# Slot-release waits for the Pool-issued source-row gathers into the four-deep `gring` ring

A Trainium2 kernel in raw Bass, reviewed for correctness before it was run.

## The reference

~~~python
import numpy as np
import jax
import jax.numpy as jnp
def _softmax(x, axis=-1):
    return jax.nn.softmax(x, axis=axis)
def _gelu(x):
    return jax.nn.gelu(x, approximate=True)
def _silu(x):
    return jax.nn.silu(x)
def _sigmoid(x):
    return jax.nn.sigmoid(x)
def _layernorm(x, axis=-1, eps=1e-05):
    m = jnp.mean(x, axis=axis, keepdims=True)
    v = jnp.var(x, axis=axis, keepdims=True)
    return (x - m) / jnp.sqrt(v + eps)
def _scatter_add(tgt, idx, src, axis=0):
    return tgt.at[idx].add(src)
def _segment_sum(src, seg, n):
    return jax.ops.segment_sum(src, seg, n)
kernel_name = 'mk_gnn_resnorm_d2_gnn_r32_619fd0'
def setup_inputs(seed: int=0):
    np.random.seed(seed)
    _w = jnp.asarray
    def _rec_inputs():
        import jax
        import jax.numpy as jnp
        _gk = jax.random.key(seed)
        x = -0.000202 + 1 * jax.random.normal(jax.random.fold_in(_gk, 1), (3125, 128), jnp.float32)
        src = jax.random.randint(jax.random.fold_in(_gk, 2), (100000,), 0, 3125, jnp.int32)
        dst = jax.random.randint(jax.random.fold_in(_gk, 3), (100000,), 0, 3125, jnp.int32)
        _o = jnp.argsort(dst, stable=True)
        src = src[_o]
        dst = dst[_o]
        edge_weight = jax.random.uniform(jax.random.fold_in(_gk, 13), (100000,), jnp.float32, 0.0, 1)
        return (x, src, dst, edge_weight)
    x, src, dst, edge_weight = _rec_inputs()
    def _L0_gnn_setup():
        import jax, jax.numpy as jnp
        import numpy as np
        N_NODES = 50000
        N_EDGES = 25000
        HID = 128
        key = jax.random.key(seed)
        ks = jax.random.split(key, 10)
        s_msg = 1.0 / np.sqrt(2 * HID + 1)
        s_u1 = 1.0 / np.sqrt(2 * HID)
        s_u2 = 1.0 / np.sqrt(HID)
        return {'z': jax.random.normal(ks[0], (N_NODES, HID), dtype=jnp.float32), 'edge_weight': jax.random.uniform(ks[1], (N_EDGES,), dtype=jnp.float32), 'edge_src': jax.random.randint(ks[2], (N_EDGES,), 0, N_NODES), 'edge_dst': jax.random.randint(ks[3], (N_EDGES,), 0, N_NODES), 'Wm': jax.random.normal(ks[4], (2 * HID + 1, HID), dtype=jnp.float32) * s_msg, 'bm': jax.random.normal(ks[5], (HID,), dtype=jnp.float32) * s_msg, 'W1': jax.random.normal(ks[6], (2 * HID, HID), dtype=jnp.float32) * s_u1, 'b1': jax.random.normal(ks[7], (HID,), dtype=jnp.float32) * s_u1, 'W2': jax.random.normal(ks[8], (HID, HID), dtype=jnp.float32) * s_u2, 'b2': jax.random.normal(ks[9], (HID,), dtype=jnp.float32) * s_u2}
    _L0_gnn_all = _L0_gnn_setup()
    _L0_gnn_in = {k: v for k, v in _L0_gnn_all.items() if k in ('Wm', 'bm', 'W1', 'b1', 'W2', 'b2')}
    del _L0_gnn_all
    def _L1_gnn_setup():
        import jax, jax.numpy as jnp
        import numpy as np
        N_NODES = 50000
        N_EDGES = 25000
        IN_CH, HID_CH, OUT_CH = (128, 256, 128)
        def _glorot(key, shape):
            fan_in, fan_out = (shape[1], shape[0])
            lim = float(np.sqrt(6.0 / (fan_in + fan_out)))
            return jax.random.uniform(key, shape, jnp.float32, -lim, lim)
        def _sage_conv(x, src, dst, Wl, bl, Wr, n_nodes):
            msg = x[src]
            agg = jax.ops.segment_sum(msg, dst, num_segments=n_nodes)
            deg = jax.ops.segment_sum(jnp.ones((src.shape[0],), x.dtype), dst, num_segments=n_nodes)
            mean = agg / jnp.maximum(deg, 1.0)[:, None]
            return mean @ Wl.T + bl + x @ Wr.T
        key = jax.random.key(seed)
        ks = jax.random.split(key, 8)
        x = jax.random.normal(ks[0], (N_NODES, IN_CH), jnp.float32)
        edge_index = jax.random.randint(ks[1], (2, N_EDGES), 0, N_NODES, jnp.int64)
        return {'x': x, 'edge_index': edge_index, 'W1l': _glorot(ks[2], (HID_CH, IN_CH)), 'b1l': jnp.zeros((HID_CH,), jnp.float32), 'W1r': _glorot(ks[3], (HID_CH, IN_CH)), 'W2l': _glorot(ks[4], (OUT_CH, HID_CH)), 'b2l': jnp.zeros((OUT_CH,), jnp.float32), 'W2r': _glorot(ks[5], (OUT_CH, HID_CH))}
    _L1_gnn_all = _L1_gnn_setup()
    _L1_gnn_in = {k: v for k, v in _L1_gnn_all.items() if k in ('W1l', 'b1l', 'W1r', 'W2l', 'b2l', 'W2r')}
    del _L1_gnn_all
    return {'x': x, 'src': src, 'dst': dst, 'edge_weight': edge_weight, 'L0_gnn_Wm': _L0_gnn_in['Wm'], 'L0_gnn_bm': _L0_gnn_in['bm'], 'L0_gnn_W1': _L0_gnn_in['W1'], 'L0_gnn_b1': _L0_gnn_in['b1'], 'L0_gnn_W2': _L0_gnn_in['W2'], 'L0_gnn_b2': _L0_gnn_in['b2'], 'L1_gnn_W1l': _L1_gnn_in['W1l'], 'L1_gnn_b1l': _L1_gnn_in['b1l'], 'L1_gnn_W1r': _L1_gnn_in['W1r'], 'L1_gnn_W2l': _L1_gnn_in['W2l'], 'L1_gnn_b2l': _L1_gnn_in['b2l'], 'L1_gnn_W2r': _L1_gnn_in['W2r']}
def reference(x, src, dst, edge_weight, L0_gnn_Wm, L0_gnn_bm, L0_gnn_W1, L0_gnn_b1, L0_gnn_W2, L0_gnn_b2, L1_gnn_W1l, L1_gnn_b1l, L1_gnn_W1r, L1_gnn_W2l, L1_gnn_b2l, L1_gnn_W2r):
    import jax
    import jax.numpy as jnp
    def _L0_gnn_ref(z, edge_weight, edge_src, edge_dst, Wm, bm, W1, b1, W2, b2):
        import jax, jax.numpy as jnp
        import numpy as np
        N_NODES = 50000
        N_EDGES = 25000
        HID = 128
        n, H = z.shape
        Wd, Ws, ww = (Wm[:H], Wm[H:2 * H], Wm[2 * H])
        msgs = z[edge_dst] @ Wd + z[edge_src] @ Ws + edge_weight[:, None] * ww[None, :] + bm
        agg = jax.ops.segment_max(msgs, edge_dst, num_segments=n)
        deg = jax.ops.segment_sum(jnp.ones_like(edge_weight), edge_dst, num_segments=n)
        agg = jnp.where(deg[:, None] > 0, agg, jnp.zeros((), dtype=z.dtype))
        W1a, W1b = (W1[:H], W1[H:])
        hidden = jax.nn.relu(z @ W1a + agg @ W1b + b1)
        return hidden @ W2 + b2
    def _L1_gnn_ref(x, edge_index, W1l, b1l, W1r, W2l, b2l, W2r):
        import jax, jax.numpy as jnp
        import numpy as np
        N_NODES = 50000
        N_EDGES = 25000
        IN_CH, HID_CH, OUT_CH = (128, 256, 128)
        def _glorot(key, shape):
            fan_in, fan_out = (shape[1], shape[0])
            lim = float(np.sqrt(6.0 / (fan_in + fan_out)))
            return jax.random.uniform(key, shape, jnp.float32, -lim, lim)
        def _sage_conv(x, src, dst, Wl, bl, Wr, n_nodes):
            msg = x[src]
            agg = jax.ops.segment_sum(msg, dst, num_segments=n_nodes)
            deg = jax.ops.segment_sum(jnp.ones((src.shape[0],), x.dtype), dst, num_segments=n_nodes)
            mean = agg / jnp.maximum(deg, 1.0)[:, None]
            return mean @ Wl.T + bl + x @ Wr.T
        src, dst = (edge_index[0], edge_index[1])
        n = x.shape[0]
        h = _sage_conv(x, src, dst, W1l, b1l, W1r, n)
        h = jax.nn.relu(h)
        out = _sage_conv(h, src, dst, W2l, b2l, W2r, n)
        return out
    edge_index = jnp.stack([src, dst])
    x = _layernorm(x + _L0_gnn_ref(x, edge_weight, src, dst, L0_gnn_Wm, L0_gnn_bm, L0_gnn_W1, L0_gnn_b1, L0_gnn_W2, L0_gnn_b2), axis=-1)
    x = _layernorm(x + _L1_gnn_ref(x, edge_index, L1_gnn_W1l, L1_gnn_b1l, L1_gnn_W1r, L1_gnn_W2l, L1_gnn_b2l, L1_gnn_W2r), axis=-1)
    return x
_drawn_inputs = setup_inputs
def setup_inputs(seed=0):
    import zlib
    import numpy as np
    out = dict(_drawn_inputs(seed))
    spreads = {'L1_gnn_b1l': (0.0, 0.1), 'L1_gnn_b2l': (0.0, 0.1)}
    factors = {'edge_weight': 8.0}
    for name, (base, spread) in spreads.items():
        noise = np.random.default_rng([zlib.crc32(name.encode()), seed]).standard_normal(out[name].shape)
        drawn = base * np.exp(spread * noise) if base else spread * noise
        out[name] = jnp.asarray(drawn.astype(out[name].dtype))
    for name, factor in factors.items():
        out[name] = (out[name] * factor).astype(out[name].dtype)
    return out
~~~

## The kernel before

This version passed the check below.

Parts that the change does not touch are left out, as marked.

~~~python
import concourse.bass as bass
from concourse import mybir
from contextlib import ExitStack
P = 128
N = 3125
F = 128
HID2 = 256
E = 100000
NT = -(-N // P)
LASTN = N - (NT - 1) * P
SB = 256
NS = -(-E // SB)
LASTE = E - (NS - 1) * SB
NG = -(-NS // 2)
BB = -(-NS // P)
BLAST = NS - (BB - 1) * P
EW = 2 * NG * SB
W = 13
COLS = NT * W
AW = N + W
AWORDS = NT * AW // 2
HR = 4
GR = 4
RAW = 5
MR = 2
WR = 2
RC = 16
XG = 4
NX = -(-NT // XG)
NODST = 4095
BIG = 1.7e38
EPS = 1e-5
SLACK = 32
NBL = -(-N // 512)
LATE = NT - 3
ROWS = 4
LOAD = 8
STEP = -(-P // ROWS)
OWN = tuple(range(STEP + 6, NG - 2, STEP))
MERGED = 22 * P
ORDER = (0, 1, 2, 3, 4, 5, 6)
PAIRS = [(t, min(2, NT - t)) for j in ORDER for t in range(4 * j, min(4 * j + 4, NT), 2)]
PAIR_STARTS = [t for t, m in PAIRS]
SOURCES = [h for t, m in PAIRS for h in range(t, t + m)]
CHUNKS = ((0, 4), (4, 8), (8, 12), (12, 16), (16, 19), (19, 22), (22, NT))
MOST = 18
CR = 8
WIDE = 8
PICKS = ((33, 19), (47, 33), (61, 47), (75, 61), (89, 75), (103, 89), (117, 103), (131, 117), (145, 131))
PICKED = tuple(g for g, _ in PICKS)
SPLITS = ((11, 0, 8), (13, 8, 16), (15, 16, 24), (16, 24, NT))
HOTS = 4
RAWS = 3
ROW = AW // 2
SPARE = 1185
FREE = 2 * SPARE
NODES = "a source node, which is below N"
STARTS = "a superbatch's first destination node, which is below N"
# ... lines 59 to 95 left out
PIECES = plan()
LOADS = [c for c, p in enumerate(PIECES) if p[4]]
DEGREES = [(32 * p + 61 + i, p, 9 * i, min(9 * i + 9, NT)) for p in range(4) for i in range(3)]
DEGREES += [(174, 4, 0, 8), (175, 4, 8, 16), (176, 4, 16, NT), (188, 5, 0, NT), (NG + 3, 6, 0, NT)]
DEGREE_SLOTS = [k for k, _, _, h1 in DEGREES if h1 == NT]
DRAIN = ((NG + 2, 0, 4), (NG + 5, 4, 8), (NG + 6, 8, 12), (NG + 8, 12, 18), (NG + 9, 18, LATE))
def landings(g):
    return sum(0 if i in PICKED else 4 - (i in OWN) for i in range(g % GR, g + 1, GR))
def hots(k):
    return [(i, h) for i, (g, a) in enumerate(PICKS) if a <= k < g
# ... lines 106 to 110 left out
def gnn_kernel(nc, x, src, dst, w, Wm, bm, W1, b1, W2, b2, W1lT, b1l, W1rT, W2lT, b2l, W2rT, out):
    f32, i32, bf16, f16, f32r = mybir.dt.float32, mybir.dt.int32, mybir.dt.bfloat16, mybir.dt.float16, mybir.dt.float32r
    ALU, ACT = mybir.AluOpType, mybir.ActivationFunctionType
    def dram(name, shape, dt=f32):
        return nc.dram_tensor(name, shape, dt, kind="Internal").ap()
# ... lines 116 to 127 left out
    with ctx:
        def sb(name, shape, dt=f32):
            return ctx.enter_context(nc.sbuf_tensor(name, shape, dt))
        def sem(name):
            return ctx.enter_context(nc.semaphore(name))
# ... lines 133 to 194 left out
        AREA = 15776
        area_at = -(-nc.sbuf_base // 32) * 32
        area = sb("area", [P, AREA])
        (aggT, xr0, xTt, _, tmp, hT, pt, zr, xr1, edge,
         src_n, lo_n, key_n, key3_n, key2_n, gring, hot_l, hot_d, hot_x, S, St, mask, sel, i_key, i_hi, i_rel, quad, raw_w) = carve(
            area,
            (f32, AW), (f32, F), (f32, P), (bf16, P), (f32, P), (f32, P), (bf16, 3, F), (f32, 2, P), (f32, P), (bf16, WR, 512),
            (i32, 2, NS), (f32, 2, NS), (f32, 2, NS), (bf16, 2, 2 * NG), (bf16, NS + 1),
            (f32, GR * 4, F),
            (bf16, HR, 2, P), (bf16, HR, 2, COLS), (bf16, HR, NT + 1),
            (f32, 2, 512), (f32, 512), (bf16, MR, 512), (f32, 2, 2, 2, W),
# ... lines 206 to 231 left out
        G_AT = AW + 5 * F + 512 + 2 * HID2
        RING_AT = G_AT + NT * 3 * F // 2
# ... lines 234 to 271 left out
        bank = [ctx.enter_context(nc.psum_tensor(f"bank{i}", [P, 512], f32)) for i in range(8)]
# ... lines 273 to 295 left out
        l_own_r, l_own = sem("l_own_r"), [sem(f"l_own{i}") for i in range(2)]
        landed = [sem(f"landed{i}") for i in range(GR)]
        l_mask = [sem(f"l_mask{i}") for i in range(MR)]
        l_wp = [sem(f"l_wp{i}") for i in range(WR)]
        l_quad, piece_ps, acc_sb = [sem(f"l_quad{i}") for i in range(2)], sem("piece_ps"), sem("acc_sb")
        t_ps, scanned, sT_ps, st_sb = sem("t_ps"), sem("scanned"), sem("sT_ps"), sem("st_sb")
        made, picked, ae_ps, ae_sb = sem("made"), sem("picked"), sem("ae_ps"), sem("ae_sb")
        l_xr, xr_ps, xr_sb = [sem(f"l_xr{i}") for i in range(2)], sem("xr_ps"), sem("xr_sb")
# ... lines 304 to 324 left out
        IN, LANDED = 96, 32
        PE_RUN, ACT_RUN, DVE_RUN = 2 * NS, NS, 3 * NS + 1
        PE_TILE, ACT_TILE, DVE_TILE = (5, 3, 0), (4, 2, 1), (7, 2, 5)
        DVE_COUNT = 3 * NS + 5
# ... lines 329 to 349 left out
        SLOTS = NG + 5 + 17
        def caster(u):
            return "pool" if u < 4 else ("act", "pool", "act", "dve")[u % NT % 4]
        def casts_before(u, who):
            return len([i for i in range(u) if caster(i) == who])
        def pairs_of(i):
            return [n for n, (t, m) in enumerate(PAIRS) if i >= 0 and t // 4 == ORDER[i]]
        def pieces(k, off=0):
            return [(c, *p) for c, p in enumerate(PIECES) if p[0] + off == k]
# ... lines 359 to 362 left out
        LAST = len(CHUNKS)
        @block.sync
        def _(sp):
# ... lines 366 to 409 left out
            def load_edges(g):
# ... lines 411 to 414 left out
                if g >= WR:
                    sp.wait_ge(t_ps, g - WR + 1)
                sp.dma_start(wp9[:, g % WR, 0:n], wp_d[:, 512 * g:512 * g + n]).then_inc(l_wp[g % WR], 16)
            sp.wait_ge(mask_st, 16 * (BB + 1))
# ... lines 419 to 424 left out
            def usual():
# ... lines 426 to 452 left out
                def own_rows(k):
                    for i, g in enumerate(OWN):
                        at = (4 * g + 3) * P
                        if k == g - STEP - 2:
                            if i >= 2:
                                sp.wait_ge(t_ps, OWN[i - 2] + 1)
                            sp.dma_start(own_r[:, i % 2, 0:P], src[at:at + P].rearrange("(o e) -> o e", o=1)).then_inc(l_own_r, 16)
                        for r in range(max(0, (k - g + STEP) * ROWS), min(P, (k - g + STEP + 1) * ROWS)):
# ... lines 461 to 500 left out
                sp.wait_ge(picked, NG)
                sp.wait_ge(t_ps, NG)
                sp.wait_ge(x1_st, 32 * 20)
                for i, (a, b) in enumerate(((0, 8), (8, 16), (16, 20))):
# ... lines 505 to 556 left out
                for j in range(NBL + 1):
# ... lines 558 to 561 left out
                    for n in pairs_of(j - 1):
                        store_r(n)
                        if n >= 1 and n + 3 < len(PAIRS):
                            load_x1(n + 3)
                for i in range(2):
# ... lines 567 to 666 left out
        def _(act):
# ... lines 668 to 729 left out
            def usual():
# ... lines 731 to 757 left out
                    if 0 < t < NT - 1:
                        act.wait_ge(zr_st, 16 * t)
                    nc.scalar.copy(zr_of(t)[:, 0, 0:size(t)], M0[:, 384:384 + size(t)]).then_inc(x1T_sb, 1)
                def hidden_of(t):
                    k = size(t)
                    act.wait_ge(v_ps, t + 1)
                    if 0 < t < NT - 1:
                        act.wait_ge(x1_st, 32 * t)
                        act.wait_ge(parts_sb, t)
                        act.wait_ge(x1T_sb, t)
                    nc.scalar.activation(hid(t)[:, 0:k], M0[:, 0:k], ACT.Relu, bias=c0_c).then_inc(hid_sb, 1)
                def copy_zr(t):
                    act.wait_ge(zr_ps, t + 1)
                    for a in range(2):
                        last = nc.scalar.activation(zr_of(t)[:, a, 0:size(t)], root_bank(t)[:, a * P:a * P + size(t)], ACT.Identity, bias=b1l_c[:, a:a + 1])
                    last.then_inc(zr_sb, 1)
                def high_part(n, h0, h1):
                    act.wait_ge(l_zs, 32)
                    k = size(h0)
                    nc.scalar.copy(zs_high[n][0:k], zs_raw[0:k, h0:h1, :]).then_inc(zs_high_sb, 1)
                def key_to_float(i):
                    act.wait_ge(l_key, 16 * (i + 1))
                    nc.scalar.copy(keys[i % 2], keys[i % 2].bitcast(i32)).then_inc(key_float, 1)
                def distance(i, h):
                    u = NT * i + h
                    act.wait_ge(key_float, i + 1)
                    if u >= RAWS:
                        act.wait_ge(hot_cast, u - RAWS + 1)
                    nc.scalar.activation(far[u % RAWS], keys[i % 2], ACT.Square, bias=node_c[:, h:h + 1], scale=-1.0).then_inc(far_made, 1)
                def make_hot(i, h):
                    u = NT * i + h
                    act.wait_ge(far_made, u + 1)
                    if u >= HOTS:
                        act.wait_ge(hot_used, u - HOTS + 1)
                    nc.scalar.activation(hot_r[u % HOTS], far[u % RAWS], ACT.Relu, bias=1.0, scale=-1.0).then_inc(hot_cast, 1)
                def make_hots(k):
                    todo = hots(k)
                    for n, (i, h) in enumerate(todo):
                        distance(i, h)
                        if n:
                            make_hot(*todo[n - 1])
                    if todo:
                        make_hot(*todo[-1])
                for k in range(SLOTS):
                    if k == 3:
                        copy_raw(4)
                    if slots(k, 2) is not None:
                        adjacent(k - 2)
                    if slots(k, 1) is not None:
                        messages(k - 1)
                    for n, (at, h0, h1) in enumerate(SPLITS):
                        if at == k:
                            high_part(n, h0, h1)
                    for i, (g, a) in enumerate(PICKS):
                        if k == a - 2:
                            key_to_float(i)
                    for t in tiles(k, 12):
                        copy_zr(t)
                    for t in tiles(k, 10):
                        copy_x1T(t)
                    for t in tiles(k, 4):
                        hidden_of(t)
                    for t in tiles(k, 7):
                        root(t)
                    for t in last_tile(k, 2, 1):
                        copy_xr(t)
                    make_hots(k + 1)
                def relu(i):
                    j = ORDER[i]
                    act.wait_ge(h1_pre, i + 1)
                    nc.scalar.activation(hB[:, i % 2, :, 0:width(j)], hB[:, i % 2, :, 0:width(j)], ACT.Relu).then_inc(h1_sb, 1)
                def split(n):
                    t, m = PAIRS[n]
                    k = size(t)
                    act.wait_ge(gr_ps, n + 1)
                    nc.scalar.copy(g_pair(n)[:, :, 0, :], bank[5 + n % 3][0:k, 0:m * HID2].rearrange("p (t f) -> p t f", f=HID2)[:, :, 0:F]).then_inc(g_high, 1)
                def cast(u):
                    j, i = divmod(u, NT)
                    a, b = columns(j)
                    if u >= CR:
                        act.wait_ge(l2_step, u - CR + 1)
                    else:
                        act.wait_ge(gr_ps, len(PAIRS))
                    nc.scalar.copy(counts[0:size(SOURCES[i]), u % CR, 0:b - a], adj[0:size(SOURCES[i]), SOURCES[i], a:b]).then_inc(cast_act, 1)
                def roots_of(j):
                    act.wait_ge(z_var, j + 1)
                    for t, m, k in parts_of(j):
                        o = t - CHUNKS[j][0]
                        last = nc.scalar.activation(sd2[0:k, j % 2, o:o + m], mv2[0:k, j % 2, o:o + m, 1], ACT.Sqrt, bias=eps[0:k, :])
                    last.then_inc(z_sd, 1)
                for j in range(NBL + 1):
                    if j < NBL:
                        relu(j)
                    for n in pairs_of(j - 1):
                        split(n)
                for u in range(LAST * NT):
                    if caster(u) == "act":
                        cast(u)
                    if u > NT and u % NT == 20:
                        roots_of(u // NT - 1)
                roots_of(LAST - 1)
            def general():
                def run(q, i):
                    act.wait_ge(q_pe, i * 2 + (pe_at(q) + 2))
                    nc.scalar.copy(q_out[:, :, :], bank[1][:, 0:SB].rearrange("p (u f) -> p u f", f=F)).then_inc(q_act, 1)
                def runs(q):
                    run(q, 0)
                    with act.Fori(1, NS - 1) as i:
                        act.wait_ge(q_in[q], i * IN)
                        run(q, i)
                    act.wait_ge(q_in[q], IN * (NS - 1))
                    run(q, NS - 1)
                runs(0)
                for t in range(NT):
                    k, at = size(t), pe_at(0) + PE_RUN + 5 * t
                    act.wait_ge(q_pe, at + 1)
                    nc.scalar.copy(q_xT[:, 0:k], bank[0][:, 0:k]).then_inc(q_act, 1)
                    act.wait_ge(q_pe, at + 3)
                    nc.scalar.copy(q_aT[:, 0:k], bank[2][:, 0:k]).then_inc(q_act, 1)
                    act.wait_ge(q_pe, at + 4)
                    nc.scalar.activation(q_h[:, 0, 0:k], bank[3][:, 0:k], ACT.Relu, bias=b1_c).then_inc(q_act, 1)
                    act.wait_ge(q_dve, dve_at(1) - NT * 7 + 7 * t + 5)
                    nc.scalar.activation(sd[0:k, 0:1], mv[0:k, 0, 1:2], ACT.Sqrt, bias=eps[0:k, :]).then_inc(q_act, 1)
                runs(1)
                for t in range(NT):
                    k, at = size(t), pe_at(1) + PE_RUN + 3 * t
                    act.wait_ge(q_pe, at + 1)
                    nc.scalar.copy(q_xT[:, 0:k], bank[0][:, 0:k])
                    nc.scalar.copy(q_aT[:, 0:k], bank[2][:, 0:k]).then_inc(q_act, 1)
                    act.wait_ge(q_pe, at + 2)
                    for a in range(2):
                        last = nc.scalar.activation(q_h[:, a, 0:k], bank[3][:, a * P:a * P + k], ACT.Relu, bias=b1l_c[:, a:a + 1])
                    last.then_inc(q_act, 1)
                runs(2)
                for t in range(NT):
                    k = size(t)
                    act.wait_ge(q_dve, dve_at(2) + DVE_RUN + 5 * t + 3)
                    nc.scalar.activation(sd[0:k, 0:1], mv[0:k, 0, 1:2], ACT.Sqrt, bias=eps[0:k, :]).then_inc(q_act, 1)
            by_shape(act, usual, general)
        @block.gpsimd
        def _(pool):
            nc.gpsimd.iota(all_i[:, :], pattern=[[P, NT]], base=0, channel_multiplier=1)
            nc.gpsimd.iota(num_i[:, :], pattern=[[P, BB]], base=0, channel_multiplier=1)
            nc.gpsimd.iota(io_i[:, :], pattern=[[1, 512]], base=0, channel_multiplier=0).then_inc(consts, 1)
            pool.wait_ge(clean, 2)
            nc.gpsimd.affine_select(out=ident[:, :], in_=ident[:, :], compare_op=ALU.not_equal, fill=1.0, base=0,
                                    pattern=[[-1, P]], channel_multiplier=1).then_inc(consts, 1)
            pool.wait_ge(l_first, 16)
            def gathers(g):
                if g in PICKED:
                    return
                if g == 2:
                    pool.wait_ge(src_ready, 1)
                if GR <= g < GR + RAW:
                    pool.wait_ge(raw_ps, g - GR + 1)
                elif g >= GR:
                    pool.wait_ge(t_ps, g - GR + 1)
                for s in supers(g):
                    for u in range(1 if g in OWN and s % 2 else 2):
                        pool.indirect_dma_start(gring[:, g % GR * 4 + s % 2 * 2 + u, :], None, x if g < RAW else zs_d[0:N, :],
                                                bass.IndirectOffsetOnAxis(ap=first_n[:, 2 * s + u:2 * s + u + 1] if g < 2 else src_n[:, u, s:s + 1], axis=0)).then_inc(landed[g % GR], 16)
            for g in range(RAW):
                gathers(g)
            pool.wait_ge(zs_st, 16 * NX)
            def usual():
                for g in range(RAW, NG):
                    gathers(g)
                def cast(u):
                    j, i = divmod(u, NT)
                    a, b = columns(j)
                    if u >= CR:
                        pool.wait_ge(l2_step, u - CR + 1)
                    elif u >= 3:
                        pool.wait_ge(gr_ps, len(PAIRS))
                    else:
                        pool.wait_ge(l1_ps, NBL)
                        pool.wait_ge(h1_pre, NBL)
                    nc.gpsimd.tensor_copy(counts[0:size(SOURCES[i]), u % CR, 0:b - a], adj[0:size(SOURCES[i]), SOURCES[i], a:b]).then_inc(cast_pool, 1)
                for u in range(LAST * NT):
                    if caster(u) == "pool":
                        cast(u)
            def general():
                pool.wait_ge(q_begin, 16 * 6)
                nc.gpsimd.iota(node_i[:, :], pattern=[[P, NT]], base=0, channel_multiplier=1).then_inc(q_noded, 1)
                def run(q, i, table, loads):
                    pool.wait_ge(q_in[q], i * IN + loads)
                    pool.sem_inc(q_noted, 1)
                    for u in range(2):
                        pool.indirect_dma_start(q_rows[:, u, :], None, table,
                                                bass.IndirectOffsetOnAxis(ap=q_idx[:, u:u + 1], axis=0)).then_inc(q_got[q], 16)
                def runs(q, table):
                    run(q, 0, table, 80)
                    with pool.Fori(1, NS - 1) as i:
                        run(q, i, table, 80)
                    run(q, NS - 1, table, 96)
                    pool.wait_ge(q_in[q], IN * NS + 16)
                def ends(q, free):
                    for t in range(NT):
                        if t:
                            pool.wait_ge(q_dve, free(t))
                        pool.indirect_dma_start(q_e[:, :], None, run_d[0:NS * SB, :],
                                                bass.IndirectOffsetOnAxis(ap=q_end[:, t:t + 1], axis=0)).then_inc(q_ends[q], 16)
                runs(0, zs_d[0:N, :])
                pool.wait_ge(q_dve, dve_at(1) - NT * 7)
                ends(0, lambda t: dve_at(1) - NT * 7 + 7 * t)
                pool.wait_ge(q_tile[0], 32 * NT)
                runs(1, x1_d[0:N, :])
                ends(1, lambda t: dve_at(2) - NT * 2 + 2 * t)
                pool.wait_ge(q_tile[1], 48 * NT)
                runs(2, g_d[0:N, :])
                ends(2, lambda t: dve_at(2) + DVE_RUN + 5 * t)
            by_shape(pool, usual, general)
        @block.vector
        def _(dve):
            linked = [0]
            def link(ins):
                linked[0] += 1
                ins.then_inc(order, 1)
                dve.wait_ge(order, linked[0])
            nc.vector.memset(src_i[:, BB - 1, :], 0)
            nc.vector.memset(dst_i[:, BB - 1, :], NODST)
            nc.vector.memset(w_s[:, BB - 1, :], 0.0)
            nc.vector.memset(dn_i[:, BB - 1:BB], N).then_inc(clean, 1)
            nc.vector.memset(ident[:, :], 0.0).then_inc(clean, 1)
            nc.vector.memset(ones_b[:, :], 1.0)
            nc.vector.memset(eps[:, :], EPS)
            nc.vector.memset(over[:, 0:4], 0.0)
            nc.vector.memset(over[:, 4:5], 1.0)
            nc.vector.memset(none_s[:, :], -BIG)
            link(nc.vector.memset(key3_n[:, :, NS:NS + 1], 0.0))
            dve.wait_ge(consts, 1)
            nc.vector.tensor_copy(i_key[:, 0:COLS], io_i[:, 0:COLS])
            nc.vector.tensor_copy(i_hi[:, 0:NT], io_i[:, 1:NT + 1])
            nc.vector.tensor_copy(i_rel[:, 0:W], io_i[:, 1:W + 1])
            nc.vector.tensor_copy(node_c[:, :], all_i[:, :])
            link(nc.vector.tensor_copy(num_f[:, :], num_i[:, :]))
            link(nc.vector.tensor_scalar(num_f[:, :], num_f[:, :], 8.0, -float(SLACK), ALU.mult, ALU.add))
            dve.wait_ge(l_src, 48)
            link(nc.vector.tensor_scalar(hi_i[:, :, :], src_i[:, :, :], 7, None, ALU.logical_shift_right))
            nc.vector.tensor_copy(hi_f[:, :, :], hi_i[:, :, :])
            dve.wait_ge(dst_f_ready, 1)
            link(nc.vector.tensor_tensor(ends_f[:, :, 0:SB - 1], dst_f[:, :, 0:SB - 1], dst_f[:, :, 1:SB], ALU.not_equal))
            dve.wait_ge(src_T, 1)
            for u in range(2):
                last = nc.vector.tensor_copy(src_n[:, u, :], bank[u][:, 0:NS])
            last.then_inc(src_ready, 1)
            dve.wait_ge(l_next, 48)
            link(nc.vector.tensor_copy(dn_f[:, :], dn_i[:, :]))
            first, after = dst_f[:, :, 0:1], dn_f[:, :].unsqueeze(2)
            link(nc.vector.tensor_tensor(ends_f[:, :, SB - 1:SB], dst_f[:, :, SB - 1:SB], after, ALU.is_lt))
            nc.vector.tensor_scalar(mask_s[:, :, :], ends_f[:, :, :], 0.5, -2 * BIG, ALU.subtract, ALU.mult).then_inc(mask_ready, 1)
            def rows_out(j):
                t, m = XG * j, min(XG, NT - XG * j)
                k = size(t)
                dve.wait_ge(zs_ps, j + 1)
                nc.vector.tensor_copy(zs_s[0:k, t:t + m, :], bank[4 + j % 2][0:k, 0:m * F].rearrange("p (t f) -> p t f", f=F)).then_inc(zs_sb, 1)
            nc.vector.tensor_reduce(count_e[:, :], ends_f[:, :, :], mybir.AxisListType.X, ALU.add)
            dve.wait_ge(l_ww, 16)
            link(nc.vector.tensor_copy(ww_p[0:1, 0, :], ww_row[0:1, :]))
            link(nc.vector.tensor_tensor(ww_res[0:1, :], ww_row[0:1, :], ww_p[0:1, 0, :], ALU.subtract))
            link(nc.vector.tensor_copy(ww_p[0:1, 1, :], ww_res[0:1, :]))
            nc.vector.tensor_tensor(ww_p[0:1, 2, :], ww_res[0:1, :], ww_p[0:1, 1, :], ALU.subtract).then_inc(ww_ready, 1)
            rows_out(0)
            dve.wait_ge(w_high, 1)
            nc.vector.tensor_tensor(res[:, 0, :], w_s[:, 0, :], wp_s[:, 0, 0, :], ALU.subtract).then_inc(w_rest, 1)
            dve.wait_ge(w_high, 2)
            nc.vector.tensor_tensor(res[:, 1:BB, :], w_s[:, 1:BB, :], wp_s[:, 0, 1:BB, :], ALU.subtract).then_inc(w_rest, 1)
            rows_out(1)
            link(nc.vector.tensor_tensor(rel[:, :, :], dst_f[:, :, :], first.broadcast_to([P, BB, SB]), ALU.subtract))
            rows_out(2)
            dve.wait_ge(w_mid, 1)
            nc.vector.tensor_tensor(wp_s[:, 2, 0, :], res[:, 0, :], wp_s[:, 1, 0, :], ALU.subtract).then_inc(w_ready0, 1)
            dve.wait_ge(src_f_ready, 1)
            nc.vector.scalar_tensor_tensor(lo_f[:, :, :], hi_f[:, :, :], -float(P), src_f[:, :, :], ALU.mult, ALU.add).then_inc(rows_ready[0], 1)
            rows_out(3)
            dve.wait_ge(w_mid, 2)
            nc.vector.tensor_tensor(wp_s[:, 2, 1:BB, :], res[:, 1:BB, :], wp_s[:, 1, 1:BB, :], ALU.subtract).then_inc(w_ready, 1)
            rows_out(4)
            nc.vector.scalar_tensor_tensor(key_f[:, :, :], hi_f[:, :, :], float(W), rel[:, :, :], ALU.mult, ALU.add).then_inc(rows_ready[1], 1)
            rows_out(5)
            nc.vector.scalar_tensor_tensor(key3_f[:, :, :], rel[:, :, :], 1.0, ends_f[:, :, :], ALU.add, ALU.mult).then_inc(rows_ready[2], 1)
            rows_out(6)
            link(nc.vector.tensor_tensor(key2_f[:, :, :], dst_f[:, :, P:SB], after.broadcast_to([P, BB, P]), ALU.is_equal))
            nc.vector.scalar_tensor_tensor(key2_f[:, :, :], hi_f[:, :, P:SB], 1.0, key2_f[:, :, :], ALU.add, ALU.mult).then_inc(rows_ready[3], 1)
            middle = dst_f[:, :, P - 1:P]
            nc.vector.tensor_tensor(bad[:, 0, :].unsqueeze(2), after, first, ALU.subtract)
            nc.vector.tensor_tensor(bad[:, 1, :].unsqueeze(2), middle, first, ALU.is_le)
            nc.vector.tensor_tensor(bad[:, 2, :].unsqueeze(2), middle, after, ALU.is_ge)
            nc.vector.tensor_tensor(bad[:, 3, :].unsqueeze(2), first, num_f[:, :].unsqueeze(2), ALU.is_lt)
            nc.vector.scalar_tensor_tensor(bad[:, 5, :].unsqueeze(2), first, 2.0 * SLACK, num_f[:, :].unsqueeze(2), ALU.subtract, ALU.is_gt)
            link(nc.vector.tensor_scalar(over[0:1, 2:3], dst_f[0:1, 0, 0:1], 0.0, None, ALU.is_gt))
            nc.vector.tensor_tensor(bad[:, 4, :], bad[:, 0, :], count_e[:, :], ALU.is_gt)
            link(nc.vector.tensor_scalar(bad[:, 0, :], bad[:, 0, :], float(W - 1), None, ALU.is_gt))
            nc.vector.tensor_reduce(over[:, 0:1], bad[:, :, 0:BB - 1], mybir.AxisListType.XY, ALU.add)
            link(nc.vector.tensor_reduce(over[0:BLAST, 1:2], bad[0:BLAST, :, BB - 1:BB], mybir.AxisListType.XY, ALU.add))
            link(nc.vector.tensor_reduce(over[:, 3:4], over[:, 0:3], mybir.AxisListType.X, ALU.add))
            nc.vector.tensor_scalar(over[:, 3:4], over[:, 3:4], 1.0, None, ALU.min).then_inc(bad_ready, 1)
            dve.wait_ge(bad_ps, 1)
            nc.vector.tensor_copy(large[0:1, 0:1], bank[4][0:1, 0:1]).then_inc(large_ready, 1)
            dve.wait_ge(wc_ps, 1)
            nc.vector.tensor_tensor(c0_c, bank[5][:, 256:257], b1_c, ALU.add)
            nc.vector.tensor_tensor(wc[:, :], bank[5][:, P:2 * P], w1a[:, :], ALU.add).then_inc(wc_sb, 1)
            dve.wait_ge(nat_sb, 7)
            def usual():
                def one_hots(g):
                    for s in supers(g):
                        if s >= HR:
                            dve.wait_ge(ae_ps, s - HR + 2)
                        r = s % HR
                        for u in range(2):
                            nc.vector.tensor_scalar(hot_l[:, r, u, :], i_key[:, 0:P], lo_n[:, u, s:s + 1], None, ALU.is_equal)
                            nc.vector.tensor_scalar(hot_d[:, r, u, :], i_key[:, 0:COLS], key_n[:, u, s:s + 1], None, ALU.is_equal)
# ... lines 1070 to 1076 left out
                def scan(g):
                    n = edges(g)
                    dve.wait_ge(t_ps, g + 1)
                    dve.wait_ge(l_mask[g % MR], 16 * (g // MR + 1))
                    if g:
# ... lines 1082 to 1250 left out
                for u in range(LAST * NT):
                    j, i = divmod(u, NT)
                    if caster(u) == "dve":
                        cast(u)
                    if j and i == 3:
                        scale(j - 1)
                    if j and i == 15:
                        residual(j - 1)
                    if j and i == 23:
                        result(j - 1)
                    if i == 24:
# ... lines 1262 to 1361 left out
        def _(pe):
# ... lines 1363 to 1399 left out
            def raw_T(g):
                pe.wait_ge(landed[g % GR], 16 * landings(g))
                pe.wait_ge(x_sb, NX)
                if g:
                    pe.wait_ge(raw_sb, g)
                for b in range(4):
                    last = nc.tensor.transpose(L_BANK[:, b * P:(b + 1) * P], gring[:, g % GR * 4 + b, :], ident[:, :])
                last.then_inc(raw_ps, 1)
            def rows_T(g):
                n, o = edges(g), T_BANK[g % 2]
                pe.wait_ge(l_wp[g % WR], 16 * (g // WR + 1))
                if g in PICKED:
                    nc.tensor.matmul(G_BANK[:, :], ww9[0:9, :], wp9[:, g % WR, 0:n], start=False, stop=True).then_inc(t_ps, 1)
                    return
                nc.tensor.matmul(o[:, 0:n], ww9[0:9, :], wp9[:, g % WR, 0:n], start=True, stop=False)
# ... lines 1415 to 1417 left out
                else:
                    pe.wait_ge(landed[g % GR], 16 * (landings(g) - 4 + n // P))
                    for b in range(n // P):
                        rows = gring[:, g % GR * 4 + b, :]
                        if g in OWN and b == 3:
                            i = OWN.index(g)
                            pe.wait_ge(l_own[i % 2], 16 * P * (i // 2 + 1))
                            rows = own[:, i % 2, :]
                        last = nc.tensor.matmul(o[:, b * P:(b + 1) * P], rows, ident[:, :],
                                                start=False, stop=b == n // P - 1, is_transpose=True)
                last.then_inc(t_ps, 1)
            raw_T(0)
            pe.wait_ge(rows_ready[0], 1)
# ... lines 1431 to 1457 left out
            def usual():
# ... lines 1459 to 1464 left out
                def adjacent(g):
                    pe.wait_ge(made, supers(g)[-1] + 1)
                    for s in supers(g):
# ... lines 1468 to 1470 left out
                        for u in range(2):
                            last = nc.tensor.matmul(o[:, 0:COLS], hot_l[:, r, u, :], hot_d[:, r, u, :], start=u == 0,
                                                    stop=u == 1 and s == 0)
                        if s:
                            last = nc.tensor.matmul(o[:, 0:COLS].rearrange("p (h w) -> p h w", w=W)[:, :, 0], hot_l[:, q, 1, :],
# ... lines 1476 to 1538 left out
                def products_of(o, a, b, h, row, start, stop):
                    k = size(h)
                    for i in range(3):
                        last = nc.tensor.matmul(o[:, 0:b - a], row[0:k, i * F:(i + 1) * F], adj[0:k, h, a:b],
                                                start=start and i == 0, stop=stop and i == 2)
                    return last
                def half_piece(c, j, h0, h1, at):
# ... lines 1546 to 1558 left out
                def pick_rows(i, h):
# ... lines 1560 to 1566 left out
                    for part_of in (zs_high[at], zs_low[at]):
                        last = nc.tensor.matmul(G_BANK.rearrange("p (a e) -> p a e", e=P), part_of[0:n, h - SPLITS[at][1], :], hot_r[u % HOTS][0:n],
                                                start=h == 0 and part_of is zs_high[at], stop=False)
                    last.then_inc(hot_used, 1)
                def drain_piece(h0, h1):
# ... lines 1572 to 1585 left out
                for k in range(SLOTS):
                    for c, _, j, h0, h1, _ in pieces(k, 1):
                        if h1 - h0 == 4 and j < 5:
                            half_piece(c, j, h0, h1, h0 + 2)
                    for c, _, j, h0, h1, _ in pieces(k):
                        half_piece(c, j, h0, h1, h0)
                        if h1 - h0 == 4 and j == 5:
                            half_piece(c, j, h0, h1, h0 + 2)
                    if k == 3:
# ... lines 1595 to 1670 left out
                for j in range(LAST):
# ... lines 1672 to 1675 left out
                    for i, h in enumerate(SOURCES):
                        u, k = j * NT + i, size(h)
                        if j == 0 and h in PAIR_STARTS:
                            pe.wait_ge(g_sb, PAIR_STARTS.index(h) + 1)
                        if j and i == 6:
                            back(j - 1)
                        pe.wait_ge({"act": cast_act, "pool": cast_pool, "dve": cast_dve}[caster(u)], casts_before(u, caster(u)) + 1)
                        for part_of in range(2):
                            last = nc.tensor.matmul(bank[j % 2][:, 0:w], g_of(h)[0:k, part_of, :], counts[0:k, u % CR, 0:w],
                                                    start=i == 0 and part_of == 0, stop=i == NT - 1 and part_of == 1)
                        last.then_inc(l2_step, 1)
                back(LAST - 1)
            def general():
# ... lines 1689 to 1722 left out
                for t in range(NT):
# ... lines 1724 to 1734 left out
                    for o, wt in ((bank[4][0:k, 0:F], q_w2l), (bank[4][0:k, F:2 * F], q_w2r)):
                        for a in range(2):
                            last = nc.tensor.matmul(o, q_h[:, a, 0:k], wt[:, a, :], start=a == 0, stop=a == 1 and wt is q_w2l)
                    last = nc.tensor.matmul(bank[4][0:k, F:2 * F], q_one[0:1, 0:k], q_b2l[0:1, :], start=False, stop=True)
                    last.then_inc(q_pe, 1)
                runs(2)
            by_shape(pe, usual, general)
_INS = ["x", "src", "dst", "edge_weight", "L0_gnn_Wm", "L0_gnn_bm", "L0_gnn_W1", "L0_gnn_b1", "L0_gnn_W2", "L0_gnn_b2",
        "L1_gnn_W1l", "L1_gnn_b1l", "L1_gnn_W1r", "L1_gnn_W2l", "L1_gnn_b2l", "L1_gnn_W2r"]
_TRANSPOSED = ["L1_gnn_W1l", "L1_gnn_W1r", "L1_gnn_W2l", "L1_gnn_W2r"]
def kernel(**inputs):
# ... lines 1746 to 1751 left out
    for name in _INS:
# ... lines 1753 to 1755 left out
        args.append(nc.dram_tensor(f"in_{name}_dram", a.shape, _mybir.dt.from_np(a.dtype), kind="ExternalInput").ap())
    args.append(nc.dram_tensor("out_0_dram", (N, F), _mybir.dt.float32, kind="ExternalOutput").ap())
# ... lines 1758 to 1761 left out
~~~

## The change

The Pool engine gathers each group's source rows into `gring`, and it waits on `t_ps` before refilling a slot that the PE has read. The change halves those waits. From group 9 on, each odd group waits for one group more than it needs, which also frees the slot of the even group that follows. The even group then issues its gathers with no wait of its own, which saves sequencer work on a Pool queue that paces the edge loop.

~~~diff
--- before.py
+++ after.py
@@ -909,10 +909,10 @@
                 if g == 2:
                     pool.wait_ge(src_ready, 1)
                 if GR <= g < GR + RAW:
                     pool.wait_ge(raw_ps, g - GR + 1)
-                elif g >= GR:
-                    pool.wait_ge(t_ps, g - GR + 1)
+                elif g >= GR and g % 2:
+                    pool.wait_ge(t_ps, g - GR + 2)
                 for s in supers(g):
                     for u in range(1 if g in OWN and s % 2 else 2):
                         pool.indirect_dma_start(gring[:, g % GR * 4 + s % 2 * 2 + u, :], None, x if g < RAW else zs_d[0:N, :],
                                                 bass.IndirectOffsetOnAxis(ap=first_n[:, 2 * s + u:2 * s + u + 1] if g < 2 else src_n[:, u, s:s + 1], axis=0)).then_inc(landed[g % GR], 16)
~~~

## The check

The check is the build for the chip, then a run in the instruction-level simulator with its race detector on. The run must end, and the outputs must be finite and agree with the reference within bounds. The ways it can end:

A. it passes
B. a data race: two accesses to the same memory (SBUF, PSUM or DRAM) that nothing orders, a PSUM bank conflict among them
C. a semaphore race: a wait that different increments can meet, or an increment or clear that is not ordered with a wait and can change what the wait sees
D. deadlock or hang: instructions wait on each other for ever, whether the build finds the cycle, the simulator stops, or the run times out
E. NaN or inf turns up in an output or on the way
F. wrong values: finite, but they differ from the reference by more than the check allows
G. a read of memory that was never written or still holds another tile's data, or an access out of bounds
H. the build refuses the kernel: no space, an operand or instruction that the hardware rules do not allow, or a check of the builder such as low-precision accumulation
I. the chip stops the program with an error

## The review, before the run

The touched object is `gring`. Group g owns blocks `g % GR * 4` to `+3`, with GR = 4. Pool DMAs write them. The PE reads them in `raw_T` (groups 0 to 4) and in the transposes of `rows_T`. `rows_T(g)` raises `t_ps` to g+1, also for a picked group. Refilling the slot for group g therefore needs `t_ps >= g-3`.

**Early groups.** Groups 4 to 8 still use `pool.wait_ge(raw_ps, g - GR + 1)`. Group 8 waits for `raw_T(4)`, which is correct. The new branch starts at g = 9.

**Plain odd/even pairs.** Group 9 waits `t_ps >= 7` and needs 6. Group 10 has no wait and needs 7, which the wait of group 9 supplies. Group 11 waits 9, and group 12 needs 9. The scheme holds as long as every even group is preceded by an odd group that really executes its wait.

**Deadlock.** An odd g waits for `rows_T(g-3)`, which consumes only gathers up to g-3, all issued earlier. The last odd group, 195, waits 193. Nothing closes a cycle.

**Groups that skip the wait.** `gathers` begins with `if g in PICKED: return`, ahead of any wait. PICKED is (33, 47, 61, 75, 89, 103, 117, 131, 145), and every entry is odd. Each picked group drops the wait on which the next even group depends.

Tracing Pool around 33:
- `gathers(31)` waits `t_ps >= 29`, so `rows_T(28)` is done.
- `gathers(32)` has no wait and needs 29, which is satisfied.
- `gathers(33)` returns at once.
- `gathers(34)` is even, so it has no wait, but it needs `t_ps >= 31`.

Pool has seen only 29 when it issues group 34. Group 34 writes blocks 8 to 11 (34 % 4 = 2), exactly the blocks of group 30. Group 30 is neither picked nor in OWN (38, 70, 102, ...), so its four blocks hold gathered rows that `rows_T(30)` reads through `rows = gring[:, g % GR * 4 + b, :]`.

Nothing orders that read, or the landing of group 30's DMAs, before group 34's writes. In this stretch Pool has no other wait, neither on `landed` nor on another PE semaphore. Before the change, group 34 carried its own wait of 31, so a skipped 33 did no harm. The same hole recurs at 48, 62, 76 and so on.

Sharing the Pool queue does not help. The Trainium skill's page "DMA: Bandwidth & Descriptors" says that DMAs on one engine or queue are not ordered in completion; the semaphore is the only order. Even FIFO landing would leave the PE's read unprotected. Eight gathers separate the wait of 31 from group 34, so the read may often finish first in time. That is timing and not an ordering edge.

**Semaphore `landed[2]`.** Slot 2 through group 30 has eight groups of four DMAs, so `rows_T(30)` waits 16·32 = 512. Group 34 adds 64 on the same semaphore without knowing that this wait has passed. Its increments could stand in for late ones of group 30, a second symptom of the same missing edge. A DMA's increment follows its write, so the conflict on `gring` should surface before the semaphore conflict does.

**Other places.**
- `gathers(35)` waits 33, so the order recovers after each hole.
- `landings` counts neither more nor fewer DMAs than before, so the PE's thresholds remain right.
- The index tiles `src_n`, `first_n` and the `zs_st` wait are unchanged.
- Shapes, dtypes, PSUM banks and numerics are unchanged.
- The build sees the same instructions with fewer waits.
- The `general()` path never reaches this branch, because only groups below RAW run before it.

The least trusted place is `elif g >= GR and g % 2:` combined with the early return for PICKED, first at group 34.

A 3%, B 77%, C 15%, D 1%, E 0.5%, F 2%, G 1%, H 0.3%, I 0.2%.

Forecast: B

## The result

The version failed with a data race.

~~~text
RaceCondition: Single-core race (core 0)
WRITE(area) without proper synchronization with prior op WRITE(area) that updates landed2 to 464, but this WRITE only waited on landed2 >= 448. Both are SDMA packets (numbered per (queue, engine) ring, over the whole run, in the order their producers registered them): prior is packets on SWDGE queue 0 (qPoolDynamic) engines 0,1,2,3,4,5,6,7,8,9,10,11,12,13,14,15 (#120 on engine 0); current is packets on SWDGE queue 0 (qPoolDynamic) engines 0,1,2,3,4,5,6,7,8,9,10,11,12,13,14,15 (#132 on engine 0): same ring (engine 0), but no packet from #120 up to (not including) #132 carries DMB or WB, and a b [cut]
Prior Instruction I-15721 :  PL DMACopy out=[dt.float32@area_set+8760:[[15776, 128], [1, 128]]] in=[dt.float32@zs_d_set:[[128, 3125], [1, 128]], dt.int32@area_set+4862:[[15776, 128], [1, 1]], R[Pool_last_index_15719]] queue=qPoolDynamic mode=Copy oob_is_err=True cce_op=AluOpType.bypass single_packet=False ant_dge_precooked=False  update:S[landed2]+=16
Current Instruction I-15758 :  PL DMACopy out=[dt.float32@area_set+8760:[[15776, 128], [1, 128]]] in=[dt.float32@zs_d_set:[[128, 3125], [1, 128]], dt.int32@area_set+4870:[[15776, 128], [1, 1]], R[Pool_last_index_15756]] queue=qPoolDynamic mode=Copy oob_is_err=True cce_op=AluOpType.bypass single_packet=False ant_dge_precooked=False  update:S[landed2]+=16
~~~

## The repair

A later version passed the same check. Against the failing version:

~~~diff
--- before.py
+++ after.py
@@ -904,19 +904,21 @@
                                     pattern=[[-1, P]], channel_multiplier=1).then_inc(consts, 1)
             pool.wait_ge(l_first, 16)
             def gathers(g):
                 if g in PICKED:
                     return
                 if g == 2:
                     pool.wait_ge(src_ready, 1)
                 if GR <= g < GR + RAW:
                     pool.wait_ge(raw_ps, g - GR + 1)
-                elif g >= GR and g % 2:
+                elif g == GR + RAW:
+                    pool.wait_ge(t_ps, g - GR + 1)
+                elif g >= GR and g % 2 == 0:
                     pool.wait_ge(t_ps, g - GR + 2)
                 for s in supers(g):
                     for u in range(1 if g in OWN and s % 2 else 2):
                         pool.indirect_dma_start(gring[:, g % GR * 4 + s % 2 * 2 + u, :], None, x if g < RAW else zs_d[0:N, :],
                                                 bass.IndirectOffsetOnAxis(ap=first_n[:, 2 * s + u:2 * s + u + 1] if g < 2 else src_n[:, u, s:s + 1], axis=0)).then_inc(landed[g % GR], 16)
             for g in range(RAW):
                 gathers(g)
             pool.wait_ge(zs_st, 16 * NX)
             def usual():
~~~

## Why

The change moves the slot-release wait onto odd groups. With `elif g >= GR and g % 2:` and `pool.wait_ge(t_ps, g - GR + 2)`, an odd group waits one step beyond its own need. The even group after it then issues with no wait.

That works only if every odd group from 9 on reaches the line. `if g in PICKED: return` stands above it, and every entry of PICKED is odd, beginning with 33. A picked group issues no gathers, so it needs no slot, but it now also drops the wait its successor relied on.

**The report counted out**

- **Place of the write.** Adding up the printed `carve` shapes in 4-byte words puts `gring` at 7736. The reported output offset 8760 is 1024 words further. At 128 words a block, that is block 8, the first block of slot 2.
- **The two groups.** The same sum puts `src_n` at 4802. The index offsets 4862 and 4870 are therefore superbatches 60 and 68, which are the first gathers of groups 30 and 34.
- **Prior count.** Slot 2 is used by groups 2, 6, ..., 30, and none of these is picked or in OWN. Groups 2 to 26 are seven groups of four gathers, which gives 16·28 = 448. The first gather of group 30 raises `landed2` to 464.
- **Ring numbers.** Groups 0 to 29 make 120 gathers, so group 30 starts at #120. Groups 30, 31 and 32 add twelve and group 33 adds none, so group 34 starts at #132.

**Where 448 comes from**

Pool does not wait on `landed` itself. Its last wait before group 34 is in `gathers(31)`, for `t_ps >= 29`. That value is raised by `rows_T(28)`, which follows `rows_T(26)` on the PE, and `rows_T(26)` waits for `landed[2]` at 448.

The wait that would cover group 30 is the 512 in `rows_T(30)`, known to Pool only from `t_ps >= 31`. So group 34's write is ordered after group 26's landing but not after group 30's. On engine 0 both writes share one ring, yet the tool says that no packet from #120 up to #132 carries `DMB or WB`, so the shared ring does not order them.

**The repair**

`elif g >= GR and g % 2 == 0:` puts the wait on even groups, which are never in PICKED. Even g waits for `t_ps >= g - 2`. It needs g - 3 for itself, and g + 1 needs g - 2, so one wait covers both. If g + 1 is picked, nothing is lost. Group 34 now waits for 32 where it needs 31.

`elif g == GR + RAW:` gives group 9 its own wait of 6. Group 8 before it waits on `raw_ps`, and the first even wait on `t_ps` comes only at group 10.

Both branches are needed, and together they cure the race: every refill is again ordered after the PE's read of the old rows, while about half the waits are still saved. The diff contains nothing else, and that version passed.

**What is not settled**

The message is cut, and it reports a single conflict. By the code, groups 48, 62 and the other successors of picked groups have the same hole, and the PE's read of group 30 is equally unordered against group 34. No run shown reported those separately. Whether any value came out wrong is also not shown.

## On a chip

It could do harm: group 34's rows may land in blocks 8 to 11 before `rows_T(30)` has read group 30's rows, or group 34's increments may help meet that wait's 512, so finite but wrong rows would enter the result, depending on timing. This rests on the code and on the Trainium skill's page "DMA: Bandwidth & Descriptors", by which sharing a queue or engine does not order the completion of two DMAs' writes. No chip run is shown.

## The review in hindsight

The review forecast B and named the cause, the slot and the first group pair. The deciding step was to state what the pairing requires, "every even group is preceded by an odd group that really executes its wait", and then to look for an odd group that does not. The early return for PICKED, with all its entries odd, answered that.

Tracing Pool through 31, 32, 33 and 34 with the value of `t_ps` at each step gave 29 held against 31 needed. The total of 512 for group 30 agrees with the tool's 448 and 464, which are the count before group 30 and the count after its first gather. The review gave most of its words to the PE's read, while the tool reported write against write. It had named that pair too, as "the landing of group 30's DMAs", and it expected the memory conflict ahead of the semaphore one. No real flaw stands out.

## What to carry to other kernels

When one trip's wait is made to cover the next trip as well, list every trip that can leave before the wait through an early return, a skip list or a different branch, and check who relied on it. Put the shared wait on the trips that are never skipped, and check the first trip after a change of semaphore on its own. Compare, at each refill of a ring slot, the semaphore value the issuing engine has really seen with the value that proves the old contents were read. DMAs on the same queue do not supply that order when an engine such as the PE reads the slot.
